# A change to a kernel

A Trainium2 kernel in raw Bass. Each change is traced through the code before it is run; then its result is given, and at the end why.

## The inputs

From the reference program:

~~~python
kernel_name = 'mk_gnn_ffn_d1_gnn_r8_2cc276'
~~~

The reference program's inputs, by name, type and shape:

~~~text
x: float32 [6250, 256]
src: int32 [100000]
dst: int32 [100000]
L0_gnn_W: float32 [256, 256]
L0_gnn_a_left: float32 [8, 32]
L0_gnn_a_right: float32 [8, 32]
L0_ffn_W_gat: float32 [256, 16]
L0_ffn_att_src: float32 [4, 4]
L0_ffn_att_dst: float32 [4, 4]
L0_ffn_b_gat: float32 [16]
L0_ffn_ln_gamma: float32 [16]
L0_ffn_ln_beta: float32 [16]
L0_ffn_W1: float32 [4, 256, 512]
L0_ffn_b1: float32 [4, 512]
L0_ffn_W2: float32 [4, 512, 256]
L0_ffn_b2: float32 [4, 256]
L0_ffn_edge_index: int32 [2, 131072]
~~~

## The kernel

This version passes the check below. Parts that the changes do not touch are left out, as marked.

~~~python
import concourse.bass as bass
from concourse import mybir
from contextlib import ExitStack
P = 128
N_NODES, D = 6250, 256
TILES = -(-N_NODES // P)
LAST_ROWS = N_NODES - (TILES - 1) * P
NODES_PAD = TILES * P
SLOT = 256
CHUNKS = SLOT // P
SPI = 8
HALF = SPI // 2
G_HEADS, G_CH = 8, 32
F_HEADS, F_CH = 4, 4
EXPERTS, HID = 4, 512
FB = HID // P
G_EDGES, F_EDGES = 100000, 131072
G_CHUNK_ROWS = -(-G_EDGES // SLOT)
G_ITERS = -(-(G_CHUNK_ROWS + TILES - 1) // SPI)
G_SLOTS = G_ITERS * SPI
G_PAD_ROWS = G_SLOTS - (TILES - 1)
G_PAD = G_PAD_ROWS * SLOT
F_ITERS = (F_EDGES + TILES * (SLOT - 1)) // SLOT // SPI
F_SLOTS = F_ITERS * SPI
assert F_SLOTS >= (F_EDGES + TILES * (SLOT - 1)) // SLOT
ALL_SLOTS = G_SLOTS + F_SLOTS
G_BLOCKS, F_BLOCKS = -(-G_SLOTS // P), -(-F_SLOTS // P)
EPP = F_EDGES // P
SC_HALF = -(-EPP // (2 * G_ITERS))
SC_COLS = 2 * SC_HALF * G_ITERS
LIST_LEN = F_BLOCKS * P * SLOT
TRASH = LIST_LEN
LIST_ALL = LIST_LEN + SC_COLS * P
# ... lines 34 to 36 left out
BIG = 2.0 ** 100
SLOPE = 0.2
# ... lines 39 to 42 left out
        self.H, self.C = heads, ch
        self.HC = heads * ch
        self.A = heads * (ch + 1)
        self.EL = self.HC
        self.SPL = self.HC + heads
        self.W = self.SPL + (3 * heads + 1) // 2
        self.i0, self.i1 = first_iter, first_iter + iters
        self.HB = min(heads, 4)
GNN = Gat(G_HEADS, G_CH, 0, G_ITERS)
FFN = Gat(F_HEADS, F_CH, G_ITERS, F_ITERS)
def build(nc, x, src, dst, g_w, a_left, a_right, w_gat, att_src, att_dst, b_gat, ln_gamma, ln_beta,
          w1, b1, w2, b2, edge_index, out, dbg=None):
    f32, bf16, i32 = mybir.dt.float32, mybir.dt.bfloat16, mybir.dt.int32
    ALU, ACT, AX = mybir.AluOpType, mybir.ActivationFunctionType, mybir.AxisListType
    ctx = ExitStack()
    with ctx:
        def sb(name, shape, dt=f32):
            return ctx.enter_context(nc.sbuf_tensor(name, shape, dt))
        def pb(name, shape, dt=f32):
            return ctx.enter_context(nc.psum_tensor(name, shape, dt))
        def sem(name):
            return ctx.enter_context(nc.semaphore(name))
# ... lines 65 to 70 left out
        f_list = dram("f_list", (LIST_ALL, 1), i32)
        X = sb("X", [P, TILES, D])
        ACC = sb("ACC", [P, TILES, G_HEADS, G_CH + 1])
        EM = sb("EM", [P, TILES, 2 * G_HEADS])
        ACC2 = sb("ACC2", [P, TILES, F_HEADS, F_CH + 1])
        EM2 = sb("EM2", [P, TILES, 2 * F_HEADS])
        TROW = sb("TROW", [1, ALL_SLOTS], i32)
        ROW = sb("ROW", [P, P])
# ... lines 79 to 81 left out
        IDF = sb("IDF", [P, P])
        IDB = sb("IDB", [P, P], bf16)
        ONES = sb("ONES", [P, P])
        UPPER = sb("UPPER", [P, P])
        SEL = sb("SEL", [3 * G_HEADS, G_HEADS, P], bf16)
        SEL2 = sb("SEL2", [3 * F_HEADS, F_HEADS, P], bf16)
# ... lines 88 to 93 stand in the diff
        U3 = sb("U3", [P, G_HEADS])
        TB = sb("TB", [P, 2, 2 * G_HEADS])
        DLT = sb("DLT", [P, 2, G_HEADS])
        AL = sb("AL", [P, 4, G_HEADS])
        L1 = sb("L1", [P, CHUNKS, G_HEADS])
        L2 = sb("L2", [P, CHUNKS, G_HEADS])
        L3 = sb("L3", [P, CHUNKS, G_HEADS])
        LG = sb("LG", [P, 2, CHUNKS, G_HEADS])
        TMPA = sb("TMPA", [P, GNN.A])
# ... lines 103 to 106 left out
        ELR = sb("ELR", [P, TILES, 2 * G_HEADS])
        TCOLS = sb("TCOLS", [P, TILES * FFN.W])
        ET = TCOLS[:, 0:TILES * (GNN.W - GNN.HC)].rearrange("p (t w) -> p t w", t=TILES)
        FT = TCOLS[:, :].rearrange("p (t w) -> p t w", t=TILES)
        WREG = sb("WREG", [P, 2 * D + 2 * (D + 2 * G_HEADS)])
        WSB = WREG[:, 0:2 * D].rearrange("p (b d) -> p b d", b=2)
# ... lines 113 to 115 left out
        ADIAG = sb("ADIAG", [P, 2, 2 * G_HEADS])
        WGAT = sb("WGAT", [P, 2, F_HEADS * F_CH])
        HF = sb("HF", [P, TILES, F_HEADS * F_CH])
# ... lines 119 to 122 left out
        S16A = sb("S16A", [P, TILES, 16])
        S16B = sb("S16B", [P, TILES, 16])
        S1 = sb("S1", [P, 4, TILES])
        LI = sb("LI", [P, 2, SLOT], i32)
        LF = sb("LF", [P, 2, SLOT])
# ... lines 128 to 133 left out
        SLOT0 = sb("SLOT0", [P, TILES + 1])
        NSL = sb("NSL", [P, TILES])
        ZERO = sb("ZERO", [P, TILES])
        TCOL = sb("TCOL", [P, G_BLOCKS + F_BLOCKS])
        CCOL = sb("CCOL", [P, G_BLOCKS])
# ... lines 139 to 145 stand in the diff
        part = [LOOP[:, at[k]:at[k + 1]] for k in range(len(sizes))]
        IDX = part[0].bitcast(i32).rearrange("p (g k) -> p g k", k=CHUNKS)
        DL = part[1].rearrange("p (g k) -> p g k", k=CHUNKS)
        POS = part[2].bitcast(i32)
        REC = part[3].bitcast(i32)
# ... lines 151 to 159 stand in the diff
        w_at = [0, EXPERTS * 2 * HID, EXPERTS * FB * D, FB * 4 * P, 4 * D, EXPERTS * D]
        w_at = [sum(w_at[:k + 1]) for k in range(len(w_at))]
        assert w_at[-1] <= at[-1]
        W1S = LOOP[:, w_at[0]:w_at[1]].rearrange("p (e k n) -> p e k n", e=EXPERTS, k=2)
        W2S = LOOP[:, w_at[1]:w_at[2]].rearrange("p (e f n) -> p e f n", e=EXPERTS, f=FB)
        HH = LOOP[:, w_at[2]:w_at[3]].rearrange("p (f n) -> p f n", f=FB)
# ... lines 166 to 178 left out
        XP = pb("XP", [P, 4, 512])
        TR = [pb(f"TR{r}", [P, 512]) for r in range(2)]
        GP = pb("GP", [P, 512])
        OP = pb("OP", [P, 512])
        s_x = sem("s_x"); s_w = sem("s_w"); s_pad = sem("s_pad"); s_padt = sem("s_padt")
        s_ge = sem("s_ge"); s_fe = sem("s_fe"); s_rows = sem("s_rows"); s_fill = sem("s_fill"); s_fillt = sem("s_fillt")
        s_fw = sem("s_fw"); s_ew = sem("s_ew"); s_c = sem("s_c"); s_iota = sem("s_iota")
        dv = sem("dv")
        s_wt = sem("s_wt"); s_pe = sem("s_pe"); s_act = sem("s_act")
        s_cidx = sem("s_cidx"); s_lrow = sem("s_lrow"); s_flist = sem("s_flist"); s_lf = sem("s_lf"); s_ltr = sem("s_ltr"); s_lcp = sem("s_lcp")
        s_xn = sem("s_xn"); s_pt = sem("s_pt"); s_xt = sem("s_xt"); s_pj = sem("s_pj"); s_ev = sem("s_ev"); s_stg = sem("s_stg")
        s_stat = sem("s_stat"); s_hist = sem("s_hist"); s_rk = sem("s_rk")
        s_tdma = [sem(f"s_tdma{r}") for r in range(2)]
        s_td2 = sem("s_td2"); s_ready = sem("s_ready")
        s_stage = [sem(f"s_stage{h}") for h in range(2)]
        s_sc = [sem(f"s_sc{h}") for h in range(2)]
        s_row = [sem(f"s_row{s}") for s in range(SPI)]
        s_tick = sem("s_tick")
        s_sf = sem("s_sf"); s_ne = sem("s_ne"); s_tr = sem("s_tr"); s_elt = sem("s_elt"); s_stc = sem("s_stc")
        s_mask = sem("s_mask"); s_red = sem("s_red"); s_b2 = sem("s_b2"); s_b3 = sem("s_b3"); s_b4 = sem("s_b4")
        s_er = sem("s_er"); s_dlt = sem("s_dlt"); s_mset = sem("s_mset"); s_alpha = sem("s_alpha")
# ... lines 200 to 209 stand in the diff
        GAT_T = {0: (ACC, EM, SEL, g_table), 1: (ACC2, EM2, SEL2, f_table)}
        @block.sync
        def _(sp):
            with nc.allow_non_contiguous_dma("small rows"):
                XL = 8
# ... lines 215 to 243 left out
                def table_rows(i, r):
                    sp.wait_ge(s_stg, 2 * i + r + 1)
                    sp.dma_start(g_table[bass.ds(256 * i + P * r, P), 0:D], STG[:, r, 0:D]).then_inc(s_tdma[r], 16)
# ... lines 247 to 255 left out
                sp.dma_start(g_table.rearrange("(t p) w -> p t w", p=P)[:, :, D:GNN.W], ET[:, :, :]).then_inc(s_ready, 16)
                def stage(gat, i, h):
                    if gat is GNN:
                        if not (isinstance(i, int) and i == 0):
                            sp.wait_ge(s_sc[h], 16 * SC_HALF * i)
                        sp.dma_start(POSB[:, h, :], POS[:, bass.ds((2 * i + h) * SC_HALF, SC_HALF)]).then_inc(s_stage[h], 16)
                        sp.dma_start(RECB[:, h, :], REC[:, bass.ds((2 * i + h) * SC_HALF, SC_HALF)]).then_inc(s_stage[h], 16)
# ... lines 263 to 269 stand in the diff
                for gat in (GNN, FFN):
                    if gat is FFN:
                        sp.wait_ge(s_sc[0], 16 * SC_HALF * G_ITERS)
                        sp.wait_ge(s_sc[1], 16 * SC_HALF * G_ITERS)
                        for b in range(F_BLOCKS):
                            if b:
                                sp.wait_ge(s_lf, G_BLOCKS + b)
                            sp.dma_start(LI[:, 0, :], f_list[b * P * SLOT:(b + 1) * P * SLOT, 0]
# ... lines 278 to 286 left out
                sp.wait_ge(s_acc, ALL_SLOTS)
# ... lines 288 to 298 left out
        def _(pool):
            pool.iota(ROWI[:, :], pattern=[[1, P]], base=0, channel_multiplier=0).then_inc(s_iota, 1)
            pool.iota(COLI[:, :], pattern=[[0, 1]], base=0, channel_multiplier=1).then_inc(s_iota, 1)
            pool.iota(POS[:, EPP:SC_COLS], pattern=[[1, SC_COLS - EPP]], base=TRASH + F_EDGES,
                      channel_multiplier=SC_COLS - EPP).then_inc(s_iota, 1)
            pool.memset(REC[:, EPP:SC_COLS], 0).then_inc(s_iota, 1)
            pool.memset(X[:, TILES - 1, :], 0.0).then_inc(s_c, 1)
            pool.memset(TICK[:, :], 0.0).then_inc(s_tick, 1)
            pool.memset(LI[:, 0, 0:SLOT], 0).then_inc(s_padt, 1)
            pool.memset(LI[:, 1, 0:SLOT], FAR).then_inc(s_padt, 1)
# ... lines 309 to 311 left out
            for b in range(G_BLOCKS):
                if b:
                    pool.wait_ge(s_lf, b)
                for k, rows in enumerate((src_rows, dst_rows)):
                    pool.indirect_dma_start(out=LI[:, k, :], out_offset=None, in_=rows,
                                            in_offset=bass.IndirectOffsetOnAxis(ap=CIDX[:, b:b + 1], axis=0)).then_inc(s_lrow, 16)
            def half(gat, i, h):
# ... lines 319 to 339 stand in the diff
            pool.iota(ftmi, pattern=[[1, EPP]], base=TRASH, channel_multiplier=EPP).then_inc(s_iota, 1)
            pool.wait_ge(s_fill, 32)
            for k, gat in enumerate((GNN, FFN)):
                if gat is GNN:
                    pool.wait_ge(s_tdma[0], 16 * (TILES // 2 + 1))
# ... lines 345 to 352 left out
        def _(act):
            def list_copies(first, blocks):
                for b in range(blocks):
# ... lines 356 to 359 left out
                    for k in range(CHUNKS):
                        act.activation(IDX[:, g0:g0 + w, k], TR[0][:, k * P:k * P + w], ACT.Copy)
                        act.activation(DL[:, g0:g0 + w, k], TR[1][:, k * P:k * P + w], ACT.Copy)
                    act.activation(TROW[0:1, g0:g0 + w], GP[0:1, 0:w], ACT.Copy).then_inc(s_act, 1)
# ... lines 364 to 366 left out
            def project(phase, i, r):
                tau = (TILES if phase else 0) + 2 * i + r
                first = isinstance(tau, int) and tau < 2
                act.wait_ge(s_pt, tau + 1)
                act.activation(XT[:, r, :, :], TR[r][:, 0:2 * P].rearrange("p (k n) -> p k n", k=2), ACT.Copy).then_inc(s_xt, 1)
                if phase == 0:
                    act.wait_ge(s_pj, tau + 1)
                    if not first:
                        act.wait_ge(s_tdma[r], 16 * i)
                        act.wait_ge(s_ev, tau - 1)
# ... lines 377 to 407 stand in the diff
            for b in range(2):
                act.activation(WA[:, b, D:D + 16], XP[:, b, D:D + 16], ACT.Copy).then_inc(s_act, 1)
            rstd(0)
            for r in range(2):
# ... lines 412 to 417 left out
            steps(GNN, 0, True, False)
            with act.Fori(1, G_ITERS - 1) as i:
                steps(GNN, i, False, False)
            steps(GNN, G_ITERS - 1, False, True)
# ... lines 422 to 439 left out
            def hidden(i, cols):
                for e in range(EXPERTS):
                    for f in range(FB):
# ... lines 443 to 446 left out
                        act.activation(HH[:, f, 0:cols], XP[:, f, 0:cols], ACT.Gelu,
                                       bias=B1C[:, e * FB + f:e * FB + f + 1]).then_inc(s_hh, 1)
# ... lines 449 to 453 left out
        def _(pe):
            pe.wait_ge(s_w, 80)
            pe.wait_ge(s_rows, 1)
            for kb in range(2):
                for ob in range(2):
                    pe.transpose(XP[:, kb, ob * P:(ob + 1) * P], WSB[:, ob, kb * P:(kb + 1) * P], IDF[:, :])
                for ob in range(2):
                    last = pe.matmul(XP[:, kb, D:D + 16], WSB[:, ob, kb * P:(kb + 1) * P], ADIAG[:, ob, :],
# ... lines 462 to 465 left out
            def lists(first, blocks):
                for b in range(blocks):
# ... lines 468 to 474 left out
                    pe.transpose(GP[0:1, 0:P], TCOL[:, n:n + 1], IDF[:, :]).then_inc(s_ltr, 1)
            def project(phase, i, r):
                tau = (TILES if phase else 0) + 2 * i + r
                first = isinstance(tau, int) and tau < 2
                pe.wait_ge(s_xn, tau + 1)
                if not first:
                    pe.wait_ge(s_xt, tau - 1)
                for k in range(2):
                    last = pe.transpose(TR[r][:, k * P:(k + 1) * P], XN[:, r, k * P:(k + 1) * P], IDF[:, :])
                last.then_inc(s_pt, 1)
                pe.wait_ge(s_xt, tau + 1)
                if not first:
                    pe.wait_ge(s_stg if phase == 0 else s_ev, tau - 1)
                w = WA if phase == 0 else WGAT
                cols = D + 16 if phase == 0 else 16
                for k in range(2):
                    last = pe.matmul((GP, OP)[r][:, 0:cols], XT[:, r, k, :], w[:, k, :], start=(k == 0), stop=(k == 1))
# ... lines 492 to 564 stand in the diff
                for r in range(2):
                    project(0, i, r)
            project(0, TILES // 2, 0)
            lists(0, G_BLOCKS)
            pe.wait_ge(s_rows, 3)
            pe.matmul(XP[:, 2, 0:TILES], ONES[:, :], CNT2[:, :], start=True, stop=True)
            pe.matmul(XP[:, 3, 0:TILES], UPPER[:, :], CNT2[:, :], start=True, stop=True).then_inc(s_rk, 1)
            steps(GNN, 0, True, False)
            with pe.Fori(1, G_ITERS - 1) as i:
                steps(GNN, i, False, False)
            steps(GNN, G_ITERS - 1, False, True)
# ... lines 576 to 591 left out
            def expert(i, cols):
                start0 = isinstance(i, int) and i == 0
                for e in range(EXPERTS):
                    for f in range(FB):
# ... lines 596 to 598 left out
                        for k in range(2):
                            last = pe.matmul(XP[:, f, 0:cols], W1S[:, e, k, f * P:(f + 1) * P],
# ... lines 601 to 607 left out
                    for j in range(cols // P):
                        for f in range(FB):
                            last = pe.matmul((TR[0], TR[1], GP, OP)[j][:, 0:D], HH[:, f, j * P:(j + 1) * P], W2S[:, e, f, :],
# ... lines 611 to 618 left out
        def _(dve):
            chain = [0]
            def link(ins):
                chain[0] += 1
                ins.then_inc(dv, 1)
                dve.wait_ge(dv, chain[0])
# ... lines 625 to 772 left out
            with dve.Fori(0, TILES) as t:
                dve.tensor_scalar(fmask, ftile, ROW[:, bass.ds(t, 1)], None, ALU.is_equal).then_inc(s_fpos, 1)
                dve.wait_ge(s_fpos, 5 * t + 1)
                dve.tensor_tensor_scan(fscan, fmask, ZERO[:, 0:1].to_broadcast([P, EPP]), BASE[:, bass.ds(t, 1)],
                                       ALU.add, ALU.add).then_inc(s_fpos, 1)
                dve.wait_ge(s_fpos, 5 * t + 2)
                dve.tensor_tensor(fscan, fscan, ftmi, ALU.subtract).then_inc(s_fpos, 1)
                dve.wait_ge(s_fpos, 5 * t + 3)
                dve.tensor_tensor(ftmp, fscan, fmask, ALU.mult).then_inc(s_fpos, 1)
                dve.wait_ge(s_fpos, 5 * t + 4)
                dve.tensor_tensor(fpos, fpos, ftmp, ALU.add).then_inc(s_fpos, 1)
# ... lines 784 to 787 left out
            dve.sem_inc(s_lcp, 1)
            def load_tiles(first_index, count):
                return [dve.value_load(TROW[0:1, bass.ds(first_index + j, 1)], min_val=0, max_val=TILES - 1)
                        for j in range(count)]
            def steps(gat, it, first, last_):
                H, C, n0 = gat.H, gat.C, it * SPI
# ... lines 794 to 881 stand in the diff
            den = ELR[:, :, 0:8]
            link(dve.tensor_scalar(den, ACC[:, :, :, G_CH], DEN_EPS, None, ALU.add))
            link(dve.reciprocal(den, den))
            accv = ACC[:, :, :, 0:G_CH]
            link(dve.tensor_tensor(accv, accv, den.unsqueeze(3).to_broadcast([P, TILES, G_HEADS, G_CH]), ALU.mult))
            link(dve.tensor_tensor(X[:, :, :].rearrange("p t (h c) -> p t h c", h=G_HEADS), accv,
                                   X[:, :, :].rearrange("p t (h c) -> p t h c", h=G_HEADS), ALU.add))
# ... lines 889 to 898 left out
            dve.sem_inc(s_lcp, 1)
# ... lines 900 to 935 left out
            sc = S4[:, 3, :, :]
# ... lines 937 to 995 left out
~~~

## The check

Each version is built for the chip and then run in the instruction-level simulator with its race detector on. The run must end, and the outputs must be finite and agree with the reference within bounds. A version can fail by a data race, a semaphore race, a deadlock, NaN or inf, wrong values, a read of memory that it has not written, or a refusal by the build. The simulator fills memory that was never written with NaN and refuses most reads of bytes that still belong to an earlier tile.

## Change 1, to the kernel above

~~~diff
--- before.py
+++ after.py
@@ -88,6 +88,7 @@
         IDXB = sb("IDXB", [P, 2, HALF, CHUNKS], i32)
         POSB = sb("POSB", [P, 2, SC_HALF], i32)
         RECB = sb("RECB", [P, 2, SC_HALF], i32)
+        DLB = sb("DLB", [P, 2, HALF, CHUNKS])
         TICK = sb("TICK", [P, 4])
         U1 = sb("U1", [P, G_HEADS])
         U2 = sb("U2", [P, G_HEADS])
@@ -139,7 +140,7 @@
         CIDX = sb("CIDX", [P, G_BLOCKS], i32)
         SCOL = sb("SCOL", [P, 1])
         JUNK = sb("JUNK", [P, 64])
-        sizes = [2 * ALL_SLOTS, 2 * ALL_SLOTS, SC_COLS, SC_COLS, SPI * CHUNKS * GNN.W, 4 * SLOT, SLOT, 2 * SLOT, SLOT,
+        sizes = [2 * ALL_SLOTS, 2 * ALL_SLOTS, SC_COLS, SC_COLS, SPI * CHUNKS * GNN.W, 4 * SLOT, SLOT, 4 * SLOT, SLOT,
                  2 * CHUNKS * GNN.A]
         LOOP = sb("LOOP", [P, sum(sizes)])
         at = [sum(sizes[:k]) for k in range(len(sizes) + 1)]
@@ -151,9 +152,17 @@
         R = part[4].rearrange("p (s k w) -> p s k w", s=SPI, k=CHUNKS)
         SF = part[5].rearrange("p (s k n) -> p s k n", s=4, k=CHUNKS)
         NE = part[6].bitcast(bf16).rearrange("p (s k n) -> p s k n", s=2, k=CHUNKS)
-        ST = part[7].rearrange("p (s k n) -> p s k n", s=2, k=CHUNKS)
+        ST = part[7].rearrange("p (s k n) -> p s k n", s=4, k=CHUNKS)
         ELT = part[8].bitcast(bf16)[0:3 * G_HEADS].rearrange("p (s k n) -> p s k n", s=2, k=CHUNKS)
         MSG = part[9].rearrange("p (s k a) -> p s k a", s=2, k=CHUNKS)
+        HP = HALF * G_HEADS
+        DT = S16A[:, :, :].rearrange("p t c -> p (t c)")[0:HP, 0:SLOT]
+        NF = S16A[:, :, :].rearrange("p t c -> p (t c)")[0:HP, SLOT:2 * SLOT + 1]
+        PEN = S16B[:, :, :].rearrange("p t c -> p (t c)")[0:HP, 0:SLOT + 1]
+        SCN = S16B[:, :, :].rearrange("p t c -> p (t c)")[0:HP, SLOT + 1:2 * SLOT + 1]
+        LAST = ELR[:, :, :].rearrange("p t c -> p (t c)")[0:HP, 0:SLOT]
+        UB = HF[:, :, :].rearrange("p t c -> p (t c)")[:, 0:2 * CHUNKS * HALF * 2 * G_HEADS] \
+            .rearrange("p (q k s v) -> p q k s v", q=2, k=CHUNKS, s=HALF)
         XN = part[5][:, 0:2 * D].rearrange("p (r d) -> p r d", r=2)
         XT = part[5][:, 2 * D:4 * D].rearrange("p (r k n) -> p r k n", r=2, k=2)
         STG = part[9][:, 0:2 * (D + 2 * G_HEADS)].rearrange("p (r d) -> p r d", r=2)
@@ -200,10 +209,21 @@
         s_gat = sem("s_gat"); s_c1 = sem("s_c1"); s_c2 = sem("s_c2"); s_c3 = sem("s_c3"); s_lg = sem("s_lg")
         s_wexp = sem("s_wexp"); s_msg = sem("s_msg"); s_out = sem("s_out"); s_e1 = sem("s_e1"); s_acc = sem("s_acc")
         s_h1 = sem("s_h1"); s_hh = sem("s_hh"); s_y = sem("s_y"); s_o1 = sem("s_o1"); s_o2 = sem("s_o2")
+        s_t1 = sem("s_t1"); s_dt = sem("s_dt"); s_nf = sem("s_nf"); s_pen = sem("s_pen"); s_scan = sem("s_scan")
+        s_last = sem("s_last"); s_t2 = sem("s_t2"); s_ub = sem("s_ub"); s_u = sem("s_u")
         s_st = sem("s_st"); s_var = sem("s_var"); s_sd = sem("s_sd"); s_x2 = sem("s_x2"); s_fpos = sem("s_fpos")
         s_bias = [sem(f"s_bias{e}") for e in range(EXPERTS)]
         s_add = [sem(f"s_add{e}") for e in range(EXPERTS)]
         block = ctx.enter_context(nc.Block())
+        def wait(eng, semaphore, value):
+            if not (isinstance(value, int) and value < 1):
+                eng.wait_ge(semaphore, value)
+        def span(first, last):
+            return range(-2 if first else 0, SPI + (2 if last else 0))
+        def staged(gat, i):
+            return 64 * i + 64 if gat is GNN else 64 * G_ITERS + 32 * (i - G_ITERS) + 32
+        def has(slot, first, last):
+            return not (first and slot < 0) and not (last and slot >= SPI)
         def bank(n, cols):
             return XP[:, n, 0:cols]
         x_full = x[0:(TILES - 1) * P, :].rearrange("(t p) d -> p t d", p=P)
@@ -263,7 +283,11 @@
                     if not (isinstance(i, int) and i == 0):
                         for s in range(h * HALF, (h + 1) * HALF):
                             sp.wait_ge(s_row[s], 32 * i)
+                        sp.wait_ge(s_sf, SPI * (i - 1) + HALF * h + HALF)
+                        if gat is GNN:
+                            sp.wait_ge(s_t1, 2 * (i - 1) + h + 1)
                     sp.dma_start(IDXB[:, h, :, :], IDX[:, bass.ds(SPI * i + HALF * h, HALF), :]).then_inc(s_stage[h], 16)
+                    sp.dma_start(DLB[:, h, :, :], DL[:, bass.ds(SPI * i + HALF * h, HALF), :]).then_inc(s_stage[h], 16)
                 sp.wait_ge(s_lcp, 1)
                 for j in range(0, TILES - 1, XL):
                     sp.dma_start(X[:, j:j + XL, :], x_full[:, j:j + XL, :]).then_inc(s_x2, 16)
@@ -319,21 +343,16 @@
                 table = g_table if gat is GNN else f_table
                 n = 2 * i + h
                 pool.wait_ge(s_tick, n + 1)
-                pool.wait_ge(s_stage[h], 48 * i + 48 if gat is GNN else 48 * G_ITERS + 16 * (i - G_ITERS) + 16)
+                pool.wait_ge(s_stage[h], staged(gat, i))
                 if not (isinstance(i, int) and i == gat.i0):
                     pool.wait_ge(s_msg, SPI * (i - 1) + HALF * h + HALF)
                 pool.tensor_tensor(TICK[:, 0:1], TICK[:, 1:2], TICK[:, 2:3], ALU.add).then_inc(s_tick, 1)
-                sc = list(range(SC_HALF)) if gat is GNN else []
                 for s in range(HALF):
                     for k in range(CHUNKS):
                         pool.indirect_dma_start(out=R[:, h * HALF + s, k, 0:gat.W], out_offset=None, in_=table,
                                                 in_offset=bass.IndirectOffsetOnAxis(ap=IDXB[:, h, s, k:k + 1], axis=0)
                                                 ).then_inc(s_row[h * HALF + s], 16)
-                        for c in sc[:2 if len(sc) > HALF * CHUNKS - (s * CHUNKS + k) - 1 else 1]:
-                            sc.remove(c)
-                            pool.indirect_dma_start(out=f_list, out_offset=bass.IndirectOffsetOnAxis(ap=POSB[:, h, c:c + 1], axis=0),
-                                                    in_=RECB[:, h, c:c + 1], in_offset=None).then_inc(s_sc[h], 16)
-                for c in sc:
+                for c in range(SC_HALF if gat is GNN else 0):
                     pool.indirect_dma_start(out=f_list, out_offset=bass.IndirectOffsetOnAxis(ap=POSB[:, h, c:c + 1], axis=0),
                                             in_=RECB[:, h, c:c + 1], in_offset=None).then_inc(s_sc[h], 16)
             pool.wait_ge(s_xn, TILES)
@@ -377,31 +396,40 @@
                     act.activation(STG[:, r, :], (GP, OP)[r][:, 0:D + 2 * G_HEADS], ACT.Copy).then_inc(s_stg, 1)
             def steps(gat, it, first, last):
                 H, C, n0 = gat.H, gat.C, it * SPI
-                for s in range(-1 if first else 0, SPI + (2 if last else 0)):
-                    if not (last and s >= SPI - 1):
-                        g = n0 + s + 1
-                        q = (s + 1) % 2
-                        act.wait_ge(s_tr, g + 1)
-                        if not (first and gat is GNN and s < 1):
-                            act.wait_ge(s_mask, g - 1)
-                        act.activation(ELT[0:3 * H, q, :, :],
-                                       TR[q][0:3 * H, 256:256 + P].bitcast(bf16).rearrange("p (k n) -> p k n", k=CHUNKS),
-                                       ACT.Copy).then_inc(s_elt, 1)
-                        if not (first and gat is GNN and s < 1):
-                            act.wait_ge(s_gat, g - 1)
-                        act.activation(ST[:, q, :, :], TR[q][:, 0:2 * P].rearrange("p (k n) -> p k n", k=CHUNKS),
+                for s in span(first, last):
+                    g = n0 + s
+                    if has(s + 2, first, last):
+                        q = s % 2
+                        act.wait_ge(s_tr, g + 3)
+                        if gat is FFN:
+                            wait(act, s_mask, g + 1)
+                            act.activation(ELT[0:3 * H, q, :, :],
+                                           TR[q][0:3 * H, 256:256 + P].bitcast(bf16).rearrange("p (k n) -> p k n", k=CHUNKS),
+                                           ACT.Copy).then_inc(s_elt, 1)
+                        wait(act, s_gat, g - 1)
+                        act.activation(ST[:, (s + 2) % 4, :, :], TR[q][:, 0:2 * P].rearrange("p (k n) -> p k n", k=CHUNKS),
                                        ACT.Copy).then_inc(s_stc, 1)
-                    if s >= 0 and not (last and s >= SPI):
-                        g = n0 + s
+                        if gat is FFN:
+                            act.activation(NE[:, q, :, :], SF[:, (s + 2) % 4, :, :], ACT.Copy, bias=-BIG, scale=BIG).then_inc(s_ne, 1)
+                    if has(s - 1, first, last):
+                        act.wait_ge(s_lg, g)
+                        wait(act, s_out, g - 2)
+                        act.activation(MSG[:, (s - 1) % 2, :, 0:gat.A].rearrange("p k (h c) -> p k h c", c=C + 1)[:, :, :, C],
+                                       LG[:, (s - 1) % 2, :, 0:H], ACT.Exp).then_inc(s_wexp, 1)
+                    if has(s, first, last):
                         act.wait_ge(s_dlt, g + 1)
-                        if not (first and gat is GNN and s < 4):
-                            act.wait_ge(s_acc, g - 3)
+                        wait(act, s_acc, g - 3)
                         act.activation(AL[:, s % 4, 0:H], DLT[:, s % 2, 0:H], ACT.Exp).then_inc(s_alpha, 1)
-                        act.wait_ge(s_lg, g + 1)
-                        if not (first and gat is GNN and s < 2):
-                            act.wait_ge(s_out, g - 1)
-                        act.activation(MSG[:, s % 2, :, 0:gat.A].rearrange("p k (h c) -> p k h c", c=C + 1)[:, :, :, C],
-                                       LG[:, s % 2, :, 0:H], ACT.Exp).then_inc(s_wexp, 1)
+                    if gat is GNN and s % HALF == HALF - 1 and has(s + 1, first, last):
+                        n = 2 * it + (s + 1) // HALF
+                        act.wait_ge(s_t1, n + 1)
+                        wait(act, s_nf, n)
+                        act.activation(DT, XP[0:HP, 0, SLOT:2 * SLOT], ACT.Copy).then_inc(s_dt, 1)
+                        act.wait_ge(s_t2, n + 1)
+                        wait(act, s_u, 4 * (n - 1))
+                        act.activation(UB[:, (s + 1) // HALF % 2, :, :, :],
+                                       XP[:, 1, 0:P].rearrange("p (k s v) -> p k s v", k=CHUNKS, s=HALF),
+                                       ACT.Copy).then_inc(s_ub, 1)
             act.wait_ge(s_wt, 1)
             for b in range(2):
                 act.activation(WA[:, b, 0:D], bank(b, D), ACT.Copy)
@@ -492,73 +520,96 @@
                 last.then_inc(s_pj, 1)
             def steps(gat, it, first, last_):
                 H, C, HB, n0 = gat.H, gat.C, gat.HB, it * SPI
-                SELG = SEL if gat is GNN else SEL2
-                NB = H // HB
-                def p1(s):
-                    g = n0 + s
-                    q = s % 2
-                    sl = s % SPI
+                def selection_t(s):
+                    g, q = n0 + s, s % 2
                     pe.wait_ge(s_sf, g + 1)
-                    pe.wait_ge(s_row[sl], it * 32 + 32 * (1 + s // SPI))
-                    if not (first and gat is GNN and s < 2):
-                        pe.wait_ge(s_stc, g - 1)
-                        pe.wait_ge(s_elt, g - 1)
-                    for k in range(CHUNKS):
-                        pe.transpose(TR[q][0:3 * H, 256 + k * 64:256 + (k + 1) * 64].bitcast(bf16),
-                                     R[:, sl, k, gat.SPL:gat.SPL + 3 * H // 2].bitcast(bf16), IDB[:, :])
+                    wait(pe, s_stc, g - 1)
+                    if gat is FFN:
+                        wait(pe, s_elt, g - 1)
+                        pe.wait_ge(s_row[s % SPI], it * 32 + 32 * (1 + s // SPI))
+                        for k in range(CHUNKS):
+                            pe.transpose(TR[q][0:3 * H, 256 + k * 64:256 + (k + 1) * 64].bitcast(bf16),
+                                         R[:, s % SPI, k, gat.SPL:gat.SPL + 3 * H // 2].bitcast(bf16), IDB[:, :])
                     for k in range(CHUNKS):
                         last = pe.transpose(TR[q][:, k * P:(k + 1) * P], SF[:, s % 4, k, :], IDF[:, :])
                     last.then_inc(s_tr, 1)
-                def p2(s):
+                def masked_logits(s):
+                    g, q = n0 + s, s % 2
+                    pe.wait_ge(s_ne, g + 1 - G_SLOTS)
+                    pe.wait_ge(s_elt, g + 1 - G_SLOTS)
+                    if not (first and s == 0):
+                        pe.wait_ge(s_red, g - G_SLOTS)
+                    for k in range(CHUNKS):
+                        o = XP[:, k, :].rearrange("p (h n) -> p h n", h=HB)
+                        pe.matmul(o, NE[:, q, k, :], IDB[:, :].unsqueeze(1).to_broadcast([P, HB, P]),
+                                  start=True, stop=False)
+                        for h in range(HB):
+                            last = pe.matmul(o[:, h, :], SEL2[0:3 * H, h, :], ELT[0:3 * H, q, k, :],
+                                             start=False, stop=(h == HB - 1))
+                    last.then_inc(s_mask, 1)
+                def rows_of_logits(s):
+                    n, h = 2 * it + s // HALF, s // HALF % 2
+                    for sl in range(h * HALF, h * HALF + HALF):
+                        pe.wait_ge(s_row[sl], it * 32 + 32 * (1 + s // SPI))
+                    pe.wait_ge(s_stage[h], staged(gat, it + s // SPI))
+                    wait(pe, s_scan, n)
+                    wait(pe, s_dt, n)
+                    for k in range(CHUNKS):
+                        pe.transpose(XP[0:HP, 0, k * P:(k + 1) * P], R[:, h * HALF:(h + 1) * HALF, k, gat.EL:gat.EL + H], IDF[:, :])
+                    for k in range(CHUNKS):
+                        last = pe.transpose(XP[0:HP, 0, SLOT + k * P:SLOT + (k + 1) * P],
+                                            DLB[:, h, :, k:k + 1].to_broadcast([P, HALF, H]), IDF[:, :])
+                    last.then_inc(s_t1, 1)
+                def maxima_back(s):
+                    n = 2 * it + s // HALF
+                    pe.wait_ge(s_last, n + 1)
+                    wait(pe, s_ub, n)
+                    for k in range(CHUNKS):
+                        o = XP[:, 1, k * 64:(k + 1) * 64].rearrange("p (s v) -> p s v", s=HALF)
+                        pe.transpose(o[:, :, 0:H], LAST[:, k * P:(k + 1) * P], IDF[0:HP, 0:HP])
+                        last = pe.transpose(o[:, :, H:2 * H], PEN[:, 1 + k * P:1 + (k + 1) * P], IDF[0:HP, 0:HP])
+                    last.then_inc(s_t2, 1)
+                def maxima(s):
                     g = n0 + s
-                    q = s % 2
-                    pe.wait_ge(s_ne, g + 1)
-                    pe.wait_ge(s_elt, g + 1)
-                    if not (first and gat is GNN and s < 1):
-                        pe.wait_ge(s_red, g)
+                    pe.wait_ge(s_ub, 2 * it + s // HALF + 1)
+                    pe.wait_ge(s_sf, g + 1)
+                    wait(pe, s_red, g - 1)
                     for k in range(CHUNKS):
-                        for b in range(NB):
-                            o = XP[:, k * NB + b, :].rearrange("p (h n) -> p h n", h=HB)
-                            pe.matmul(o, NE[:, q, k, :], IDB[:, :].unsqueeze(1).to_broadcast([P, HB, P]),
-                                      start=True, stop=False)
-                            for h in range(HB):
-                                last = pe.matmul(o[:, h, :], SELG[0:3 * H, b * HB + h, :], ELT[0:3 * H, q, k, :],
-                                                 start=False, stop=(h == HB - 1))
-                    last.then_inc(s_mask, 1)
-                def p3(s):
-                    g = n0 + s
-                    q = s % 2
+                        last = pe.matmul(XP[:, 2 + s % 2, 0:2 * H], SF[:, s % 4, k, :], UB[:, s // HALF % 2, k, s % HALF, :],
+                                         start=(k == 0), stop=(k == CHUNKS - 1))
+                    last.then_inc(s_u, 1)
+                def at_edges(s):
+                    g, q = n0 + s, s % 2
                     pe.wait_ge(s_b4, g + 1)
                     pe.wait_ge(s_er, g + 1)
                     pe.wait_ge(s_stc, g + 1)
-                    if not (first and gat is GNN and s < 1):
-                        pe.wait_ge(s_c3, g)
+                    wait(pe, s_c3, g)
                     for k in range(CHUNKS):
-                        last = pe.matmul(GP[:, k * 2 * H:(k + 1) * 2 * H], ST[:, q, k, :], TB[:, q, 0:2 * H],
+                        last = pe.matmul(GP[:, k * 2 * H:(k + 1) * 2 * H], ST[:, s % 4, k, :], TB[:, q, 0:2 * H],
                                          start=True, stop=True, skip_group_check=True)
                     last.then_inc(s_gat, 1)
-                def p4(s):
+                def sums(s):
                     g = n0 + s
                     pe.wait_ge(s_msg, g + 1)
-                    if not (first and gat is GNN and s < 1):
-                        pe.wait_ge(s_acc, g)
+                    wait(pe, s_acc, g)
                     for k in range(CHUNKS):
                         last = pe.matmul(OP[:, 0:gat.A], SF[:, s % 4, k, :], MSG[:, s % 2, k, 0:gat.A],
                                          start=(k == 0), stop=(k == CHUNKS - 1))
                     last.then_inc(s_out, 1)
-                if first:
-                    p1(0)
-                    p2(0)
-                for s in range(SPI + (1 if last_ else 0)):
-                    nxt = not (last_ and s >= SPI - 1)
-                    if nxt:
-                        p1(s + 1)
-                    if s < SPI:
-                        p3(s)
-                    if nxt:
-                        p2(s + 1)
-                    if not (first and s == 0):
-                        p4(s - 1)
+                for s in span(first, last_):
+                    if gat is FFN and has(s + 1, first, last_):
+                        masked_logits(s + 1)
+                    if has(s + 2, first, last_):
+                        selection_t(s + 2)
+                    if has(s, first, last_):
+                        at_edges(s)
+                    if gat is GNN and s % HALF == HALF - 1 and has(s + 1, first, last_):
+                        rows_of_logits(s + 1)
+                        maxima_back(s + 1)
+                    if gat is GNN and has(s + 1, first, last_):
+                        maxima(s + 1)
+                    if has(s - 1, first, last_):
+                        sums(s - 1)
             for r in range(2):
                 project(0, 0, r)
             with pe.Fori(1, TILES // 2) as i:
@@ -794,88 +845,103 @@
                 acc, em = (ACC, EM) if gat is GNN else (ACC2, EM2)
                 begin = 0 if first else -2
                 tiles = load_tiles(n0 + begin, SPI - begin)
-                def tile_of(s):
-                    return tiles[s - begin]
-                def a(s):
-                    g = n0 + s
-                    sf = SF[:, s % 4, :, :]
-                    dve.tensor_tensor(sf, ROW[:, :].unsqueeze(1).to_broadcast([P, CHUNKS, P]),
-                                      DL[:, bass.ds(g, 1), :].squeeze(1).unsqueeze(2).to_broadcast([P, CHUNKS, P]),
-                                      ALU.is_equal).then_inc(s_sf, 1)
-                    dve.wait_ge(s_sf, g + 1)
-                    dve.tensor_scalar(NE[:, s % 2, :, :], sf, 1.0, BIG, ALU.subtract, ALU.mult).then_inc(s_ne, 1)
-                def b(s):
-                    g = n0 + s
-                    q = s % 2
-                    t = tile_of(s)
-                    er = em[:, bass.ds(t, 1), 0:H].squeeze(1)
-                    mx = em[:, bass.ds(t, 1), H:2 * H].squeeze(1)
-                    dve.wait_ge(s_mask, g + 1)
-                    dve.tensor_reduce(U1[:, 0:H], XP[:, 0:CHUNKS * H // gat.HB, :]
-                                      .rearrange("p b n -> p (b n)").rearrange("p (k h n) -> p h k n", k=CHUNKS, h=H),
-                                      AX.XY, ALU.max).then_inc(s_red, 1)
-                    dve.tensor_scalar(TB[:, q, 0:H], er, 1.0, None, ALU.mult).then_inc(s_er, 1)
-                    dve.wait_ge(s_red, g + 1)
-                    dve.tensor_tensor(U2[:, 0:H], U1[:, 0:H], er, ALU.add).then_inc(s_b2, 1)
-                    dve.wait_ge(s_b2, g + 1)
-                    dve.scalar_tensor_tensor(U3[:, 0:H], U2[:, 0:H], SLOPE, U2[:, 0:H], ALU.mult, ALU.max).then_inc(s_b3, 1)
-                    dve.wait_ge(s_b3, g + 1)
-                    if not (first and gat is GNN and s == 0):
-                        dve.wait_ge(s_mset, g)
-                    dve.tensor_tensor(TB[:, q, H:2 * H], U3[:, 0:H], mx, ALU.max).then_inc(s_b4, 1)
-                    dve.wait_ge(s_b4, g + 1)
-                    dve.tensor_tensor(DLT[:, q, 0:H], mx, TB[:, q, H:2 * H], ALU.subtract).then_inc(s_dlt, 1)
-                    dve.wait_ge(s_dlt, g + 1)
-                    dve.tensor_scalar(mx, TB[:, q, H:2 * H], 1.0, None, ALU.mult).then_inc(s_mset, 1)
-                def c(s):
-                    g = n0 + s
-                    gp = GP[:, 0:CHUNKS * 2 * H].rearrange("p (k n) -> p k n", k=CHUNKS)
-                    rel = R[:, s % SPI, :, gat.EL:gat.EL + H]
-                    dve.wait_ge(s_gat, g + 1)
-                    dve.tensor_tensor(L1[:, :, 0:H], rel, gp[:, :, 0:H], ALU.add).then_inc(s_c1, 1)
-                    dve.wait_ge(s_c1, g + 1)
-                    dve.scalar_tensor_tensor(L2[:, :, 0:H], L1[:, :, 0:H], SLOPE, L1[:, :, 0:H], ALU.mult, ALU.max).then_inc(s_c2, 1)
-                    dve.wait_ge(s_c2, g + 1)
-                    dve.tensor_tensor(L3[:, :, 0:H], L2[:, :, 0:H], gp[:, :, H:2 * H], ALU.subtract).then_inc(s_c3, 1)
-                    dve.wait_ge(s_c3, g + 1)
-                    dve.tensor_scalar(LG[:, s % 2, :, 0:H], L3[:, :, 0:H], 0.0, None, ALU.min).then_inc(s_lg, 1)
-                def d(s):
-                    g = n0 + s
-                    sl = s % SPI
-                    m = MSG[:, s % 2, :, 0:gat.A].rearrange("p k (h c) -> p k h c", c=C + 1)
-                    dve.wait_ge(s_wexp, g + 1)
-                    dve.tensor_tensor(m[:, :, :, 0:C], R[:, sl, :, 0:gat.HC].rearrange("p k (h c) -> p k h c", c=C),
-                                      m[:, :, :, C:C + 1].to_broadcast([P, CHUNKS, H, C]), ALU.mult).then_inc(s_msg, 1)
-                def e(s):
-                    g = n0 + s
-                    t = tile_of(s)
-                    ac = acc[:, bass.ds(t, 1), :, :].squeeze(1)
-                    tmp = TMPA[:, 0:gat.A].rearrange("p (h c) -> p h c", c=C + 1)
-                    dve.wait_ge(s_alpha, g + 1)
-                    if not (first and gat is GNN and s == 0):
-                        dve.wait_ge(s_acc, g)
-                    dve.tensor_tensor(tmp, ac, AL[:, s % 4, 0:H].unsqueeze(2).to_broadcast([P, H, C + 1]), ALU.mult).then_inc(s_e1, 1)
-                    dve.wait_ge(s_e1, g + 1)
-                    dve.wait_ge(s_out, g + 1)
-                    dve.tensor_tensor(ac, tmp, OP[:, 0:gat.A].rearrange("p (h c) -> p h c", c=C + 1), ALU.add).then_inc(s_acc, 1)
-                if first:
-                    a(0)
-                for s in range(SPI + (2 if last_ else 0)):
-                    if not (last_ and s >= SPI - 1):
-                        a(s + 1)
-                    if s < SPI:
-                        b(s)
-                    if s - 1 < SPI and not (first and s < 1):
-                        d(s - 1)
-                    if s < SPI:
-                        c(s)
-                    if not (first and s < 2):
-                        e(s - 2)
+                def er(s):
+                    return em[:, bass.ds(tiles[s - begin], 1), 0:H].squeeze(1)
+                def top(s):
+                    return em[:, bass.ds(tiles[s - begin], 1), H:2 * H].squeeze(1)
+                def sums_of(s):
+                    return acc[:, bass.ds(tiles[s - begin], 1), :, :].squeeze(1)
+                tmp = TMPA[:, 0:gat.A].rearrange("p (h c) -> p h c", c=C + 1)
+                gp = GP[:, 0:CHUNKS * 2 * H].rearrange("p (k n) -> p k n", k=CHUNKS)
+                base = 0 if gat is GNN else G_SLOTS
+                for s in span(first, last_):
+                    g, q = n0 + s, s % 2
+                    has_a, has_b = has(s + 2, first, last_), has(s, first, last_)
+                    has_c, has_e = has(s - 1, first, last_), has(s - 2, first, last_)
+                    r = (s - 1) % 2
+                    if has_b and gat is FFN:
+                        dve.wait_ge(s_mask, g + 1 - base)
+                        dve.tensor_reduce(U1[:, 0:H], XP[:, 0:CHUNKS, :].rearrange("p k (h n) -> p h k n", h=H),
+                                          AX.XY, ALU.max).then_inc(s_red, 1)
+                    if has_b:
+                        dve.tensor_scalar(TB[:, q, 0:H], er(s), 1.0, None, ALU.mult).then_inc(s_er, 1)
+                    if has_e:
+                        dve.wait_ge(s_alpha, g - 1)
+                        wait(dve, s_acc, g - 2)
+                        dve.tensor_tensor(tmp, sums_of(s - 2), AL[:, (s - 2) % 4, 0:H].unsqueeze(2).to_broadcast([P, H, C + 1]),
+                                          ALU.mult).then_inc(s_e1, 1)
+                    if has_c:
+                        dve.wait_ge(s_gat, g)
+                        dve.tensor_tensor(L1[:, :, 0:H], R[:, (s - 1) % SPI, :, gat.EL:gat.EL + H], gp[:, :, 0:H],
+                                          ALU.add).then_inc(s_c1, 1)
+                    if has_b and gat is GNN:
+                        dve.wait_ge(s_u, g + 1)
+                        wait(dve, s_b2, g)
+                        dve.scalar_tensor_tensor(U1[:, 0:H], XP[:, 2 + q, H:2 * H], BIG, XP[:, 2 + q, 0:H],
+                                                 ALU.add, ALU.subtract).then_inc(s_red, 1)
+                    if has_c:
+                        dve.wait_ge(s_c1, g)
+                        dve.scalar_tensor_tensor(L2[:, :, 0:H], L1[:, :, 0:H], SLOPE, L1[:, :, 0:H], ALU.mult, ALU.max).then_inc(s_c2, 1)
+                    if has_b:
+                        dve.wait_ge(s_red, g + 1)
+                        if gat is GNN:
+                            dve.tensor_tensor(U2[:, 0:H], er(s), U1[:, 0:H], ALU.subtract).then_inc(s_b2, 1)
+                        else:
+                            dve.tensor_tensor(U2[:, 0:H], er(s), U1[:, 0:H], ALU.add).then_inc(s_b2, 1)
+                    if has_a:
+                        if (s + 2) % HALF == 0:
+                            dve.wait_ge(s_stage[(s + 2) // HALF % 2], staged(gat, it + (s + 2) // SPI))
+                        wait(dve, s_out, g - 1)
+                        dve.tensor_tensor(SF[:, (s + 2) % 4, :, :], ROW[:, :].unsqueeze(1).to_broadcast([P, CHUNKS, P]),
+                                          DLB[:, (s + 2) // HALF % 2, (s + 2) % HALF, :].unsqueeze(2).to_broadcast([P, CHUNKS, P]),
+                                          ALU.is_equal).then_inc(s_sf, 1)
+                    if has_c:
+                        dve.wait_ge(s_c2, g)
+                        dve.tensor_tensor(L3[:, :, 0:H], L2[:, :, 0:H], gp[:, :, H:2 * H], ALU.subtract).then_inc(s_c3, 1)
+                    if has_b:
+                        dve.wait_ge(s_b2, g + 1)
+                        dve.scalar_tensor_tensor(U3[:, 0:H], U2[:, 0:H], SLOPE, U2[:, 0:H], ALU.mult, ALU.max).then_inc(s_b3, 1)
+                    if has_c:
+                        dve.wait_ge(s_c3, g)
+                        dve.tensor_scalar(LG[:, r, :, 0:H], L3[:, :, 0:H], 0.0, None, ALU.min).then_inc(s_lg, 1)
+                    if has_b:
+                        dve.wait_ge(s_b3, g + 1)
+                        wait(dve, s_mset, g)
+                        dve.tensor_tensor(TB[:, q, H:2 * H], U3[:, 0:H], top(s), ALU.max).then_inc(s_b4, 1)
+                    if has_e:
+                        dve.wait_ge(s_e1, g - 1)
+                        dve.wait_ge(s_out, g - 1)
+                        dve.tensor_tensor(sums_of(s - 2), tmp, OP[:, 0:gat.A].rearrange("p (h c) -> p h c", c=C + 1),
+                                          ALU.add).then_inc(s_acc, 1)
+                    if has_b:
+                        dve.wait_ge(s_b4, g + 1)
+                        dve.tensor_tensor(DLT[:, q, 0:H], top(s), TB[:, q, H:2 * H], ALU.subtract).then_inc(s_dlt, 1)
+                    if has_c:
+                        m = MSG[:, r, :, 0:gat.A].rearrange("p k (h c) -> p k h c", c=C + 1)
+                        dve.wait_ge(s_wexp, g)
+                        dve.tensor_tensor(m[:, :, :, 0:C], R[:, (s - 1) % SPI, :, 0:gat.HC].rearrange("p k (h c) -> p k h c", c=C),
+                                          m[:, :, :, C:C + 1].to_broadcast([P, CHUNKS, H, C]), ALU.mult).then_inc(s_msg, 1)
+                    if has_b:
+                        dve.wait_ge(s_dlt, g + 1)
+                        dve.tensor_scalar(top(s), TB[:, q, H:2 * H], 1.0, None, ALU.mult).then_inc(s_mset, 1)
+                    if gat is GNN and s % HALF == HALF - 1 and has(s + 1, first, last_):
+                        n = 2 * it + (s + 1) // HALF
+                        dve.wait_ge(s_dt, n + 1)
+                        wait(dve, s_t2, n)
+                        dve.tensor_tensor(NF[:, 1:SLOT], DT[:, 1:SLOT], DT[:, 0:SLOT - 1], ALU.not_equal).then_inc(s_nf, 1)
+                        dve.wait_ge(s_nf, n + 1)
+                        dve.tensor_scalar(PEN, NF, -BIG, None, ALU.mult).then_inc(s_pen, 1)
+                        dve.wait_ge(s_pen, n + 1)
+                        dve.tensor_tensor_scan(SCN, PEN[:, 0:SLOT], XP[0:HP, 0, 0:SLOT], -BIG, ALU.add, ALU.max).then_inc(s_scan, 1)
+                        dve.wait_ge(s_scan, n + 1)
+                        dve.tensor_tensor(LAST, SCN, NF[:, 1:SLOT + 1], ALU.mult).then_inc(s_last, 1)
             def loop(gat):
                 steps(gat, gat.i0, True, False)
                 with dve.Fori(gat.i0 + 1, gat.i1 - 1) as i:
                     steps(gat, i, False, False)
                 steps(gat, gat.i1 - 1, False, True)
+            dve.memset(NF[:, 0:1], 1.0)
+            link(dve.memset(NF[:, SLOT:SLOT + 1], 1.0))
             loop(GNN)
             dve.wait_ge(s_x2, 16 * (TILES - 1) // 8)
             dve.wait_ge(s_acc, G_SLOTS)
~~~

### Trace

1. Hunks in order.
 - `DLB` [128,2,4,2] is added. `sizes[7]` grows from 2 to 4 SLOT, which is 2 KiB.
 - `ST` becomes four deep. `DT`, `NF`, `PEN`, `SCN`, `LAST` and `UB` alias S16A, S16B, ELR and HF.
 - Nine semaphores and the helpers `wait`, `span`, `staged` and `has` are added.
 - SP stages `DLB` beside `IDXB`, with waits on s_sf and s_t1.
 - Pool waits on `staged(...)` and issues its scatters after the gathers.
 - ACT gets new step bodies, and the ELT and NE copies run only for FFN.
 - PE gets a segmented maximum for GNN through XP banks 0 to 3; masked logits remain only for FFN.
 - DVE is rewritten as one interleaved step and gains a scan.

2. Constants. G_CHUNK_ROWS = 391, so G_ITERS = ceil(439/8) = 55 and G_SLOTS = 440. F_ITERS = (143567//256)//8 = 560//8 = 70, so F_SLOTS = 560. HP = 32. S16A and S16B have 784 columns. `NF` ends at 513, `SCN` ends at 513, `LAST` needs 256 of ELR's 784, and `UB` needs 2*2*4*16 = 256 of HF's 784. Everything fits.

3. Is `staged` the right count? A GNN stage has four DMAs (POSB, RECB, IDXB, DLB), giving 64. An FFN stage has two, giving 32. At i = 55 the value is 64*55+32, which agrees. Could POSB of i+1 fill the count early? It waits for `s_sc[h]` at 16*SC_HALF*(i+1), and those scatters are issued only after Pool saw 64*i+64. The full count had therefore arrived first.

4. Overwrite of `DLB`. Its readers are DVE's `is_equal` and PE's transposes. SP waits `s_sf >= SPI*(i-1)+HALF*h+HALF` and, for GNN, `s_t1 >= 2*(i-1)+h+1`. For the first FFN stage the t1 wait is absent. The last GNN transposes of half 1 belong to s=3, and DVE waits `s_dt` at the end of its own s=3 before writing slot 7's SF at s=5. The s_sf wait therefore covers them.

5. GNN start. `span(True, False)` is -2..7. At s=-2 DVE writes SF[0], PE transposes it and ACT copies ST[0]. At s=-1, `-1 % 4 == 3` and `has(0)` hold, so n=0: PE rows_of_logits(0) needs s_row[0..3] >= 32, which Pool's half(0,0) supplies. ACT makes DT, DVE makes NF, PEN, SCN and LAST, PE sends the maxima back, ACT writes UB, and PE's maxima(0) gives s_u=1. Each wait is met by an instruction whose own waits lie earlier, so there is no cycle.

6. GNN middle, s=7. rows_of_logits(8) waits s_row[0..3] >= 32*it+64. Pool half(it+1,0) needs s_msg >= 8*it+4, which is slot 3 of this iteration and is done. DVE at s=6 waits stage[0] for it+1, which needs s_row at 32*(it+1) and s_sf at 8*it+4, both past. This proceeds.

7. PSUM and SBUF order in GNN.
 - Bank 0: ACT reads columns 256 to 511, and DVE's scan reads 0 to 255 only after s_dt. PE's next write waits s_scan and s_dt at n. The Trainium skill says accesses of two engines to one bank and quadrant must be kept apart, and these are.
 - Bank 1: written after s_last n+1 and s_ub n.
 - Banks 2 and 3: s_red >= g-1 covers slot s-2.
 - UB waits s_u at 4*(n-1). SCN's reuse is covered through s_t2, which follows s_last. ST's fourfold reuse waits s_gat at g-1. SF's reuse waits s_out at g-1.

8. Values in GNN. `NF` is 1 where the destination changes, and its ends are set by memset before the loop with a linked wait. The scan adds -2^100 at a segment start, which absorbs the old state, then takes the maximum. `SCN*NF[next]` leaves one value per segment. PEN shifted by one gives -BIG where a destination is present. `(V+BIG)-LAST` is -max if present and BIG if absent, so er - U1 is er+max or about -BIG. This is finite and correct, and the scan has only one PSUM tensor input.

9. Which counters now count only FFN? `s_ne` and `s_elt` are incremented under `if gat is FFN`. `s_mask` is incremented only in `masked_logits`, called under `gat is FFN`. They stay at 0 through all 440 GNN slots. The waits must therefore be relative to G_SLOTS. PE: `s_ne, g + 1 - G_SLOTS` and `s_elt, g + 1 - G_SLOTS` are relative. DVE: `s_mask, g + 1 - base` with base = G_SLOTS is relative.

10. ACT is the odd one: `wait(act, s_mask, g + 1)` under FFN, with `g = n0 + s` absolute. At the first FFN step, n0 = 55*8 = 440 and s = -2, so g = 438 and the wait is s_mask >= 439. `wait` skips only values below 1; the relative value would be -1 and skipped, but 439 is emitted. s_mask is 0 there.

11. Can s_mask reach 439? The first `masked_logits(0)` at PE's s=-1 waits `s_ne >= 1` and `s_elt >= 1`. Both are produced by ACT after the blocked instruction: the ELT copy follows the wait at once, and the NE copy comes later in the same block. ACT holds at 439, PE holds at 1, and DVE then holds on s_mask >= 1 at s=0. This is a closed cycle. No printed line adds to s_mask anywhere else.

12. A further FFN fault: s_red is incremented in GNN as well (440 times), yet `masked_logits` waits `s_red, g - G_SLOTS`, for example 1 when the count is already 440. PE could rewrite XP banks 0 and 1 while DVE still reduces the previous slot. Execution does not reach that point, since the first mask matmul is never issued.

13. Space. About 2.1 KB is added per partition. The full total cannot be formed from the printed lines. Semaphores number about 100 of the 256 on the core, of which some are reserved.

14. Weighing. The GNN phase closes on its printed waits. Step 10 is met on every schedule at the first FFN step and precedes the s_red race. The expected result is a hang: ACT waits for a mask count that depends on ACT's own later copies.

Verdict before the run: it deadlocks (chance of passing: 3 in 100).

### Result

The version was refused by the build.

~~~text
AssertionError: matmul: the stationary operand (lhsT) lowers to [[14232, 128], [552, 4], [1, 8]], which must be a [K, M] pattern with exactly one free dimension (got 3 dims including the partition dim); slice or rearrange lhsT so its free dims merge (the compiler back end: "RHS AP can only have one free dimension")
  line 481, in build: @block.tensor
  line 623, in _: steps(GNN, 0, True, False)
  line 607, in steps: rows_of_logits(s + 1)
  line 558, in rows_of_logits: pe.transpose(XP[0:HP, 0, k * P:(k + 1) * P], R[:, h * HALF:(h + 1) * HALF, k, gat.EL:gat.EL + H], IDF[:, :])
~~~

## Trying a fix

The message names the stationary operand of the first transpose in `rows_of_logits`: four slots at step 552, eight heads at step 1. The slots lie one slot row apart, so these free dimensions cannot merge into the single one required. The change added this line; its second transpose repeats the slip with `DLB` broadcast at step 0. A repair must gather both into 32 adjacent columns first. ACT can do so where it already waits for `s_t1`, in columns 256 to 383 of `HF`, behind `UB`. `maxima_back` writes four separate runs from a flat identity; a matmul with matching views removes that doubt. Hidden behind the refusal are step 10's absolute `s_mask` count, step 12's `s_red` count, and in `selection_t` an absolute `s_elt` count that step 9 missed.

~~~diff
--- before.py
+++ after.py
@@ -164,4 +164,6 @@
         UB = HF[:, :, :].rearrange("p t c -> p (t c)")[:, 0:2 * CHUNKS * HALF * 2 * G_HEADS] \
             .rearrange("p (q k s v) -> p q k s v", q=2, k=CHUNKS, s=HALF)
+        CMP = HF[:, :, :].rearrange("p t c -> p (t c)")[:, 4 * CHUNKS * HP:6 * CHUNKS * HP] \
+            .rearrange("p (a k n) -> p a k n", a=2, k=CHUNKS)
         XN = part[5][:, 0:2 * D].rearrange("p (r d) -> p r d", r=2)
         XT = part[5][:, 2 * D:4 * D].rearrange("p (r k n) -> p r k n", r=2, k=2)
@@ -211,5 +213,5 @@
         s_h1 = sem("s_h1"); s_hh = sem("s_hh"); s_y = sem("s_y"); s_o1 = sem("s_o1"); s_o2 = sem("s_o2")
         s_t1 = sem("s_t1"); s_dt = sem("s_dt"); s_nf = sem("s_nf"); s_pen = sem("s_pen"); s_scan = sem("s_scan")
-        s_last = sem("s_last"); s_t2 = sem("s_t2"); s_ub = sem("s_ub"); s_u = sem("s_u")
+        s_last = sem("s_last"); s_t2 = sem("s_t2"); s_ub = sem("s_ub"); s_u = sem("s_u"); s_cmp = sem("s_cmp")
         s_st = sem("s_st"); s_var = sem("s_var"); s_sd = sem("s_sd"); s_x2 = sem("s_x2"); s_fpos = sem("s_fpos")
         s_bias = [sem(f"s_bias{e}") for e in range(EXPERTS)]
@@ -403,5 +405,5 @@
                         act.wait_ge(s_tr, g + 3)
                         if gat is FFN:
-                            wait(act, s_mask, g + 1)
+                            wait(act, s_mask, g + 1 - G_SLOTS)
                             act.activation(ELT[0:3 * H, q, :, :],
                                            TR[q][0:3 * H, 256:256 + P].bitcast(bf16).rearrange("p (k n) -> p k n", k=CHUNKS),
@@ -423,4 +425,14 @@
                     if gat is GNN and s % HALF == HALF - 1 and has(s + 1, first, last):
                         n = 2 * it + (s + 1) // HALF
+                        h = (s + 1) // HALF % 2
+                        for sl in range(h * HALF, h * HALF + HALF):
+                            act.wait_ge(s_row[sl], it * 32 + 32 * (1 + (s + 1) // SPI))
+                        act.wait_ge(s_stage[h], staged(gat, it + (s + 1) // SPI))
+                        for k in range(CHUNKS):
+                            act.activation(CMP[:, 0, k, :].rearrange("p (s v) -> p s v", s=HALF),
+                                           R[:, h * HALF:(h + 1) * HALF, k, gat.EL:gat.EL + H], ACT.Copy)
+                            packed = act.activation(CMP[:, 1, k, :].rearrange("p (s v) -> p s v", s=HALF),
+                                                    DLB[:, h, :, k:k + 1].to_broadcast([P, HALF, H]), ACT.Copy)
+                        packed.then_inc(s_cmp, 1)
                         act.wait_ge(s_t1, n + 1)
                         wait(act, s_nf, n)
@@ -526,5 +538,5 @@
                     wait(pe, s_stc, g - 1)
                     if gat is FFN:
-                        wait(pe, s_elt, g - 1)
+                        wait(pe, s_elt, g - 1 - G_SLOTS)
                         pe.wait_ge(s_row[s % SPI], it * 32 + 32 * (1 + s // SPI))
                         for k in range(CHUNKS):
@@ -539,5 +551,5 @@
                     pe.wait_ge(s_elt, g + 1 - G_SLOTS)
                     if not (first and s == 0):
-                        pe.wait_ge(s_red, g - G_SLOTS)
+                        pe.wait_ge(s_red, g)
                     for k in range(CHUNKS):
                         o = XP[:, k, :].rearrange("p (h n) -> p h n", h=HB)
@@ -549,15 +561,13 @@
                     last.then_inc(s_mask, 1)
                 def rows_of_logits(s):
-                    n, h = 2 * it + s // HALF, s // HALF % 2
-                    for sl in range(h * HALF, h * HALF + HALF):
-                        pe.wait_ge(s_row[sl], it * 32 + 32 * (1 + s // SPI))
-                    pe.wait_ge(s_stage[h], staged(gat, it + s // SPI))
+                    n = 2 * it + s // HALF
+                    pe.wait_ge(s_cmp, n + 1)
                     wait(pe, s_scan, n)
                     wait(pe, s_dt, n)
                     for k in range(CHUNKS):
-                        pe.transpose(XP[0:HP, 0, k * P:(k + 1) * P], R[:, h * HALF:(h + 1) * HALF, k, gat.EL:gat.EL + H], IDF[:, :])
+                        pe.transpose(XP[0:HP, 0, k * P:(k + 1) * P], CMP[:, 0, k, :], IDF[:, :])
                     for k in range(CHUNKS):
                         last = pe.transpose(XP[0:HP, 0, SLOT + k * P:SLOT + (k + 1) * P],
-                                            DLB[:, h, :, k:k + 1].to_broadcast([P, HALF, H]), IDF[:, :])
+                                            CMP[:, 1, k, :], IDF[:, :])
                     last.then_inc(s_t1, 1)
                 def maxima_back(s):
@@ -567,6 +577,9 @@
                     for k in range(CHUNKS):
                         o = XP[:, 1, k * 64:(k + 1) * 64].rearrange("p (s v) -> p s v", s=HALF)
-                        pe.transpose(o[:, :, 0:H], LAST[:, k * P:(k + 1) * P], IDF[0:HP, 0:HP])
-                        last = pe.transpose(o[:, :, H:2 * H], PEN[:, 1 + k * P:1 + (k + 1) * P], IDF[0:HP, 0:HP])
+                        ident = IDF[0:HP, 0:HP].rearrange("p (s v) -> p s v", s=HALF)
+                        pe.matmul(o[:, :, 0:H], LAST[:, k * P:(k + 1) * P], ident,
+                                  start=True, stop=True, skip_group_check=True)
+                        last = pe.matmul(o[:, :, H:2 * H], PEN[:, 1 + k * P:1 + (k + 1) * P], ident,
+                                         start=True, stop=True, skip_group_check=True)
                     last.then_inc(s_t2, 1)
                 def maxima(s):
~~~

Both stationary operands become 32 adjacent columns. ACT waits for the gathers and the staged `DLB`, and `s_cmp` releases PE. The previous half's `s_t1` wait protects reuse of `CMP`, which ends at column 384 of 784. The FFN counts now agree with their increments, so step 10's cycle opens and XP waits for its reduction. The remaining risk lies in code the build never reached: the scan, its aliases and left-out users of `HF`, `S16A` or `ELR`. Chance of passing: 57 in 100.

The patched version was refused by the build.

~~~text
AssertionError: scalar_tensor_tensor: in0 and in1 cannot both be in PSUM; an instruction reads at most one non-scalar input from PSUM (copy one to SBUF first)
  line 682, in build: @block.vector
  line 958, in _: loop(GNN)
  line 952, in loop: steps(gat, gat.i0, True, False)
  line 893, in steps: dve.scalar_tensor_tensor(U1[:, 0:H], XP[:, 2 + q, H:2 * H], BIG, XP[:, 2 + q, 0:H],
~~~

### A second try, on top of the first

The run shows the first fault gone: every PE body now builds, and a second refusal that it hid appears, in DVE's first GNN step. At s=0 the change's `scalar_tensor_tensor` takes both `XP[:, 2 + q, H:2 * H]` and `XP[:, 2 + q, 0:H]` from PSUM. The Trainium skill's PSUM page allows a VectorE instruction one tensor input from there. Step 8 counted the scan's inputs but not this line's. One half must pass through SBUF first, between `s_u` and `s_red`. `U3` serves: its last reader was awaited through `s_b4` in the previous step, and its next write waits for `s_b2`, after the subtraction. The scan, `L1`, `L3` and the addition into `sums_of` each take one PSUM input.

~~~diff
--- before.py
+++ after.py
@@ -213,5 +213,5 @@
         s_h1 = sem("s_h1"); s_hh = sem("s_hh"); s_y = sem("s_y"); s_o1 = sem("s_o1"); s_o2 = sem("s_o2")
         s_t1 = sem("s_t1"); s_dt = sem("s_dt"); s_nf = sem("s_nf"); s_pen = sem("s_pen"); s_scan = sem("s_scan")
-        s_last = sem("s_last"); s_t2 = sem("s_t2"); s_ub = sem("s_ub"); s_u = sem("s_u"); s_cmp = sem("s_cmp")
+        s_last = sem("s_last"); s_t2 = sem("s_t2"); s_ub = sem("s_ub"); s_u = sem("s_u"); s_cmp = sem("s_cmp"); s_abs = sem("s_abs")
         s_st = sem("s_st"); s_var = sem("s_var"); s_sd = sem("s_sd"); s_x2 = sem("s_x2"); s_fpos = sem("s_fpos")
         s_bias = [sem(f"s_bias{e}") for e in range(EXPERTS)]
@@ -891,6 +891,7 @@
                         dve.wait_ge(s_u, g + 1)
                         wait(dve, s_b2, g)
-                        dve.scalar_tensor_tensor(U1[:, 0:H], XP[:, 2 + q, H:2 * H], BIG, XP[:, 2 + q, 0:H],
-                                                 ALU.add, ALU.subtract).then_inc(s_red, 1)
+                        dve.tensor_scalar(U3[:, 0:H], XP[:, 2 + q, H:2 * H], BIG, None, ALU.add).then_inc(s_abs, 1)
+                        dve.wait_ge(s_abs, g + 1)
+                        dve.tensor_tensor(U1[:, 0:H], U3[:, 0:H], XP[:, 2 + q, 0:H], ALU.subtract).then_inc(s_red, 1)
                     if has_c:
                         dve.wait_ge(s_c1, g)
~~~

Each of the two instructions now reads one PSUM tensor, and `U1` receives the same value as intended. `s_abs` counts GNN slots only and is awaited only there, at g + 1, so its count agrees. `s_red` still follows both reads of the bank. No space is added. What remains is the first simulated run: races over the aliases, the scan's values, the left-out users of those buffers, and the FFN phase, whose DVE body has not been built. Chance of passing: 62 in 100.

The patched version passed the check.

The run confirms the patched version as a whole, simulated and not run on a chip. It cures both refusals. No run tested the FFN counts or the matmul form in `maxima_back` alone. "One half must pass through SBUF first" is too strong: one instruction may combine one bank half with `er(s)` and write the result to SBUF, and a second may then combine that result with the other half. "A repair must gather both into 32 adjacent columns first" is too strict as well: 32 columns at one constant step would also form a single free dimension. The patch gives up PE's direct reads of `R` and `DLB` in `rows_of_logits`, and the single-instruction `U1`.

## Why change 1 failed

The rule comes from the message: lhsT needs "exactly one free dimension". Before the change each stationary slice on these paths, such as `SF[:, s % 4, k, :]`, was one adjacent run per partition, so it met the rule.

The second rule limits a VectorE instruction to one tensor input from PSUM. The old `U1` reduction read a single PSUM tensor, and `U2` then worked from SBUF.

On a chip. The build refuses this version, so no program exists and nothing reaches a chip.

The trace in hindsight. Step 5 followed the semaphores of `rows_of_logits(0)` and never wrote out the strides of its stationary operands. The printed layout of `R` was enough to show that slots and heads cannot merge.

Step 8 checked only the scan for PSUM inputs and passed over the GNN `scalar_tensor_tensor` into `U1`. The PSUM page says that VectorE, given two such inputs, reads the second as zeros (not run here).

Of PE's waits on these counters, step 9 listed only those in `masked_logits`, so "ACT is the odd one" in step 10 is false. Steps 10, 11 and 14 name a real bad count but the wrong order. PE would stop earlier, in `selection_t(0)`, at `wait(pe, s_elt, g - 1)` with value 439, and ACT would then hold at `s_tr` 441, before its `s_mask` wait (not run). The patched version makes the `s_mask` and `s_elt` waits relative to G_SLOTS.

Step 12 was right about `s_red`. The patched version waits for the absolute count `g`, since GNN still increments it.

To carry over. When a change feeds a sliced or broadcast multi-dimensional view to a transpose or as lhsT, write out its steps and confirm that the free dimensions merge into one. For each new VectorE instruction, count the tensor inputs that lie in PSUM.
